# A change to a kernel

A Trainium2 kernel in raw Bass for eight cores. Each change is traced through the code before it is run; then its result is given, and at the end why.

## The inputs

From the reference program:

~~~python
kernel_name = 'mk_decoder_preln_d1_seqx_r4_030a76'
~~~

The reference program's inputs, by name, type and shape, before any split over the cores:

~~~text
x: float32 [8, 256, 256]
ctx_1024: float32 [8, 77, 256]
L0_attn_Wq: float32 [256, 256]
L0_attn_Wk: float32 [256, 256]
L0_attn_Wv: float32 [256, 256]
L0_attn_Wo: float32 [256, 256]
L0_xattn_Wq: float32 [256, 256]
L0_xattn_bq: float32 [256]
L0_xattn_Wk: float32 [256, 256]
L0_xattn_bk: float32 [256]
L0_xattn_Wv: float32 [256, 256]
L0_xattn_bv: float32 [256]
L0_xattn_Wo: float32 [256, 256]
L0_xattn_bo: float32 [256]
L0_ffn_w1: float32 [1024, 256]
L0_ffn_conv_w: float32 [1024, 1, 3]
L0_ffn_conv_b: float32 [1024]
L0_ffn_w2: float32 [256, 1024]
~~~

## The kernel

This version passes the check below. Parts that the changes do not touch are left out, as marked.

~~~python
from contextlib import ExitStack
import numpy as np
import concourse.bass as bass
from concourse import mybir
ALU = mybir.AluOpType
ACT = mybir.ActivationFunctionType
AX = mybir.AxisListType
F32 = mybir.dt.float32
BF16 = mybir.dt.bfloat16
NCORES = 8
P = 128
T, D = 256, 256
TT = T // P
DK = D // P
NH, HD = 16, 16
NS = 77
FH = 1024
NC = FH // P
ROW = 32
Q_NORM, K_NORM, INV_POS, INV_NEG = HD, HD + 1, HD + 2, HD + 3
DROWS = HD + 4
PAIRS = NH // 2
G = 4
NG = NH // G
GROUPS = TT * NG
CH = G * TT * P
L8 = P // HD
XB = G * NS
EPS = 1e-5
TINY = 1e-16
HUGE = 1e16
RMAX = 1e6
ROUND = 12582912.0
ONE_ROOT = (4, 5, 6, 7)
ACT_RELU = (0, 1)
POOL_SUMS = (0, 1, 2, 3)
IN_B = (1, 3, 5)
CONV_PAIRS = (0, 1)
SILU_ORDER = (0, 2, 3, 1)
POOL_YZ = (1,)
ACT_ZQ = 3
ZQ_ORDER = (0, 2, 3, 1)
TAPS = 3
def layer(nc, x, ctxT, wqk, wv, wo, xwq, xbqk, xwkv, xbv, xwo, xbo, w1, cw, cb, w2, ident_d, parity_d, out):
    with ExitStack() as stack:
        def sb(name, shape, dt=F32):
            return stack.enter_context(nc.sbuf_tensor(name, shape, dt))
        def ps(name, shape):
            return stack.enter_context(nc.psum_tensor(name, shape, F32))
        def sem(name):
            return stack.enter_context(nc.semaphore(name))
# ... lines 52 to 67 left out
        CW, CB = sb("CW", [P, NC, 3]), sb("CB", [P, NC])
        wsum, wmean, wrec = sb("wsum", [P, 2, 2]), sb("wmean", [P, 2]), sb("wrec", [P, 2])
        X = sb("X", [P, TT, D])
        XN = sb("XN", [P, TT, D])
        XNT = sb("XNT", [P, DK, T])
        NRM = sb("NRM", [P, TT, 2, NH])
        ONE_N, NOT0, INV = (sb(s, [P, TT, 2, NH]) for s in ("ONE_N", "NOT0", "INV"))
        OTHER = sb("OTHER", [P, 2, TT, NH])
        E = sb("E", [P, 3, TT, NH, ROW])
        QKT = sb("QKT", [P, NG, 2, T])
        INVT = sb("INVT", [P, NG, T])
        V = sb("V", [P, TT, NH, ROW])
        U = sb("U", [P, GROUPS, CH])
        S = sb("S", [P, GROUPS, CH])
        R1 = sb("R1", [P, GROUPS - len(ONE_ROOT), CH])
        SQ = R1[:, 0, :].rearrange("p (t s h d) -> p t s h d", t=TT, s=2, d=HD)
        OT = sb("OT", [P, TT, NG * P])
        RZ = sb("RZ", [P, TT, NH])
        Z = sb("Z", [P, TT, D])
        ZT = sb("ZT", [P, TT, DK, P])
        CT = sb("CT", [P, DK, NS])
        KX = sb("KX", [P, DK, 2, NS])
        VX = sb("VX", [NS, NH, ROW])
        X1B = sb("X1B", [P, TT, D])
        EXNT = sb("EXNT", [P, TT, DK, P])
        QX = sb("QX", [P, TT, DK, P])
        MX = sb("MX", [P, TT, NH])
        def late(first, n, form="p c -> p c", **sizes):
            place = E[:, :, :, :, :].rearrange("p s t h r -> p (s t h r)")
            return place[:, first:first + n].rearrange(form, **sizes)
        PX = R1[:, :, :].rearrange("p m c -> p (m c)")[:, 0:TT * NH * NS].rearrange("p (t h s) -> p t h s", t=TT, s=NS)
        PXT = sb("PXT", [NS, TT, NH, P])
        OX = late(0, L8 * P, "p (l t) -> p l t", l=L8)
        RX = sb("RX", [P, 2, 4, G])
        ZX = late(L8 * P, G * P, "p (j l d) -> p j l d", j=G, l=L8)
        ZXT = sb("ZXT", [P, DK, T])
        X2 = sb("X2", [P, TT, D])
        FXN = sb("FXN", [P, TT, D])
        XQT = sb("XQT", [P, DK, T], BF16)
# ... lines 107 to 109 left out
        HC = U[:, 0:3, :].rearrange("p m c -> p (m c)")[:, 0:NC * (T + 2)].rearrange("p (c t) -> p c t", c=NC)
        Y = S[:, 0:2, :].rearrange("p m c -> p (m c)").rearrange("p (c t) -> p c t", c=NC)
        HM = sb("HM", [P, TT, NC // 2])
        YZ = S[:, 2:4, :].rearrange("p m c -> p (m c)").rearrange("p (c t) -> p c t", c=NC)
        ZQ = U[:, 3, :].bitcast(BF16).rearrange("p (c t) -> p c t", c=NC)
        TAP = S[:, NG:NG + 2, :].rearrange("p m c -> p (m c)")[:, 0:TAPS * 2 * len(CONV_PAIRS) * P].rearrange("p (k c f) -> p k c f", k=TAPS, f=P)
        OUT = Z
        pA = ps("pA", [P, 4, 512])
        pB_banks = ps("pB", [P, 4, 512])
        pB = [pB_banks[:, i, :] for i in range(4)]
# ... lines 120 to 140 left out
        pv_full, ot_read, ob_full, rz_made, z_made, zT_full, zT_read, y_full = (
            sem(s) for s in ("pv_full", "ot_read", "ob_full", "rz_made", "z_made", "zT_full", "zT_read", "y_full"))
        x1b_made, exT_full, exT_read, qx_full, qx_read, sx_full, mx_made, sx_read, px_made = (
            sem(s) for s in ("x1b_made", "exT_full", "exT_read", "qx_full", "qx_read", "sx_full", "mx_made", "sx_read", "px_made"))
        pT_full, xo_full, ox_put, xb_full, rx_made, zx_made, zxT_full, yx_full, x2_made = (
            sem(s) for s in ("pT_full", "xo_full", "ox_put", "xb_full", "rx_made", "zx_made", "zxT_full", "yx_full", "x2_made"))
        am_made, iv_made, f_rounded, xq_full, xq_read, sr_full, sr_read = (
            sem(s) for s in ("am_made", "iv_made", "f_rounded", "xq_full", "xq_read", "sr_full", "sr_read"))
# ... lines 149 to 153 left out
        def y_bank(tt):
            return (pA[:, 0, 0:D], pB[1][:, 0:D])[tt]
        sources = (lambda tt: X[:, tt, :], y_bank, lambda tt: pA[:, tt, 0:D])
        for s, src, dst in zip("BEF", sources, (XN, XN, FXN)):
            norms[s] = dict(src=src, dst=dst, st=sb(s + "st", [P, TT, 6]), mv=sb(s + "mv", [P, TT, 2]),
                            ve=sb(s + "ve", [P, TT]), rs=sb(s + "rs", [P, TT]), stats=sem(s + "_stats"),
                            moments=sem(s + "_moments"), vareps=sem(s + "_vareps"), rstd=sem(s + "_rstd"), xn=sem(s + "_xn"))
        x_v = x.rearrange("b (t p) d -> p (b t) d", p=P)
        out_v = out.rearrange("b (t p) d -> p (b t) d", p=P)
        def flat(ap):
            return ap.rearrange("p a b -> p (a b)")
        def dve_stats(v, s, tt):
            n = norms[s]
            v.bn_stats(n["st"][:, tt, :], n["src"](tt)).then_inc(n["stats"], 1)
        def dve_variance(v, s, tts):
            n, a, m = norms[s], tts[0], tts[-1] + 1
            v.wait_ge(n["stats"], m)
            for tt in tts:
                v.bn_aggr(n["mv"][:, tt, :], n["st"][:, tt, :]).then_inc(n["moments"], 1)
            v.wait_ge(n["moments"], m)
            v.tensor_scalar(n["ve"][:, a:m], n["mv"][:, a:m, 1], EPS, None, ALU.add).then_inc(n["vareps"], len(tts))
        def dve_moments(v, s, tts):
            for tt in tts:
                dve_stats(v, s, tt)
            dve_variance(v, s, tts)
        def pool_rstd(g, s, tts):
            n, a, m = norms[s], tts[0], tts[-1] + 1
            g.wait_ge(n["vareps"], m)
            g.tensor_tensor(n["rs"][:, a:m], n["ve"][:, a:m], minus_half[:, a:m], ALU.pow).then_inc(n["rstd"], len(tts))
        def dve_normalise(v, s, tt):
            n = norms[s]
            v.wait_ge(n["rstd"], tt + 1)
            v.tensor_scalar(n["dst"][:, tt, :], n["src"](tt), n["mv"][:, tt, 0:1], n["rs"][:, tt:tt + 1],
                            ALU.subtract, ALU.mult).then_inc(n["xn"], 1)
        def pe_transposes(pe, bank, src, tt):
            for k in range(DK):
                last = pe.transpose(bank[:, k * P:(k + 1) * P], src[:, tt, k * P:(k + 1) * P], ident[:, :])
            return last
        def pe_warm(pe, n, bank, src):
            for _ in range(n):
                pe.matmul(bank, src[:, :], src[:, :].unsqueeze(1).broadcast_to([P, 4, P]), start=True, stop=True)
        def pe_xT(pe, tt):
            pe.wait_ge(norms["B"]["xn"], tt + 1)
            pe_transposes(pe, pB[tt], XN, tt).then_inc(xT_full, 1)
        def pe_qk(pe, k):
            pe.wait_ge(wqk_in[k], 16)
            for tt in range(TT):
                pe.wait_ge(xT_read, tt + 1)
                last = pe.matmul(pB[2 + tt][:, :], XNT[:, k, tt * P:(tt + 1) * P], Wqk[:, k, :], start=(k == 0), stop=(k == DK - 1))
                if k == DK - 1:
                    last.then_inc(qk_full, 1)
        def pe_v(pe):
            for tt in range(TT):
                for k in range(DK):
                    last = pe.matmul(pB[0][:, tt * D:(tt + 1) * D], XNT[:, k, tt * P:(tt + 1) * P], Wv[:, k, :], start=(k == 0), stop=(k == DK - 1))
            last.then_inc(v_full, 1)
        CHUNKS = [("QK", 0), ("INV", 0), ("QK", 1), ("QK", 2), ("INV", 1), ("QK", 3)]
        ACT_CHUNKS = (0, 3, 5)
        DVE_CHUNKS = (1, 2, 4)
        def chunk_read(pe, n):
            which = n in DVE_CHUNKS
            pe.wait_ge(eT_read[which], (ACT_CHUNKS, DVE_CHUNKS)[which].index(n) + 1)
        def chunk_bank(n):
            return pB[1 + (n + 1) % 3]
        def pe_eT(pe, n):
# ... lines 219 to 223 left out
            if n >= 3:
                chunk_read(pe, n - 3)
            bank = chunk_bank(n)
            parts = ((1, c), (0, c)) if what == "QK" else ((2, 2 * c), (2, 2 * c + 1))
            for i, (s, heads) in enumerate(parts):
                if n == 0 and s == 0:
                    pe.wait_ge(i_put, 4)
                for tt in range(TT):
                    o = (i * TT + tt) * P
                    last = pe.transpose(bank[:, o:o + P], E[:, s, tt, G * heads:G * (heads + 1), :].rearrange("p h r -> p (h r)"), ident[:, :])
            last.then_inc(eT_full, 1)
        def chunk_put(copy, n):
            what, c = CHUNKS[n]
            dst = QKT[:, c] if what == "QK" else INVT[:, 2 * c:2 * c + 2]
            return copy(dst.rearrange("p s t -> p (s t)"), chunk_bank(n)[:, :]).then_inc(eT_read[n in DVE_CHUNKS], 1)
        def group_banks(m):
            return pB_banks if m in IN_B else pA
        def pe_group(pe, m):
            qh, c = divmod(m, NG)
# ... lines 243 to 253 left out
            for left, first in ((QKT[:, c, 0], 0), (INVT[:, c], T)):
                for kt in range(TT):
                    for i in range(G):
                        rows, o = slice(ROW * i, ROW * i + DROWS), first + kt * P
                        last = pe.matmul(banks[:, i, o:o + P], left[rows, kt * P:(kt + 1) * P], QKT[rows, c, 1, qh * P:(qh + 1) * P], start=True, stop=True)
            last.then_inc(r_full, 1)
        def distances(m):
            return group_banks(m)[:, :, 0:T]
        def inverses(m):
            return group_banks(m)[:, :, T:2 * T]
# ... lines 264 to 272 left out
                for kt in range(TT):
                    last = pe.matmul(pB[0][ROW * i:ROW * (i + 1), g * P:(g + 1) * P], V[:, kt, G * g + i, :], w[:, i, kt, :],
                                     start=(kt == 0), stop=(kt == TT - 1))
            last.then_inc(pv_full, 1)
        def pe_ob(pe, tt):
            pe.wait_ge(ot_read, tt + 1)
            for g in range(NG):
                last = pe.transpose(pB[1 - tt][:, g * P:(g + 1) * P], OT[:, tt, g * P:(g + 1) * P], ident[:, :])
            last.then_inc(ob_full, 1)
        def pe_zT(pe, tt):
            pe.wait_ge(z_made, tt + 1)
            pe.wait_ge(*((w_mean, 1) if tt == 0 else (kv_read, 5)))
            pe_transposes(pe, pB[2 + tt][:, 0:D], Z, tt).then_inc(zT_full, 1)
        def pe_residual(pe, bank, src, tt):
            pe.matmul(bank, ident[:, :], src[:, tt, :], start=True, stop=False)
        def pe_y(pe, tt):
            pe.wait_ge(zT_read, tt + 1)
            for k in range(DK):
                last = pe.matmul(y_bank(tt), ZT[:, tt, k, :], Wo[:, k, :], start=False, stop=(k == DK - 1))
            last.then_inc(y_full, 1)
        def pe_kv(pe):
            pe.wait_ge(ctx_in, 16 * 5)
            pe.wait_ge(u_made, IN_B[-1] + 1)
            for o in range(DK):
                for k in range(DK):
                    pe.matmul(pB[3][:, o * NS:(o + 1) * NS], XWkv[:, k, o * P:(o + 1) * P], CT[:, k, :], start=(k == 0), stop=(k == DK - 1))
            for k in range(DK):
                last = pe.matmul(pB[3][0:NS, D:2 * D], CT[:, k, :], XWkv[:, k, D:2 * D], start=(k == 0), stop=(k == DK - 1))
            last.then_inc(kv_full, 1)
        def pe_wtot(pe):
            pe.wait_ge(w_abs, 4)
            pe.wait_ge(c_set, 4)
            pe.wait_ge(u_made, IN_B[-1] + 1)
            for n in range(2):
                last = pe.matmul(pB[2][:, 0:2], ones[:, :], wsum[:, n, :], start=(n == 0), stop=(n == 1))
            last.then_inc(w_tot, 1)
        def pe_exT(pe, tt):
            pe.wait_ge(norms["E"]["xn"], tt + 1)
            pe_transposes(pe, pB[2 + tt][:, 0:D], XN, tt).then_inc(exT_full, 1)
        def pe_qx(pe, tt):
            pe.wait_ge(exT_read, tt + 1)
            for o in range(DK):
                for k in range(DK):
                    last = pe.matmul(pB[2 + tt][:, D + o * P:D + (o + 1) * P], XWq[:, k, o * P:(o + 1) * P], EXNT[:, tt, k, :], start=(k == 0), stop=(k == DK - 1))
            last.then_inc(qx_full, 1)
        def pe_sx(pe, tt, b):
            pe.wait_ge(qx_read, DK * (tt + 1))
            if tt == 0:
                pe.wait_ge(x1b_made, 1)
                pe.wait_ge(kv_read, 5)
            else:
                pe.wait_ge(pT_read[b % 2], b // 2 + 1)
            rows = slice(ROW * b, ROW * (b + 1))
            for o in range(DK):
                last = pe.matmul(pA[:, b, o * 2 * NS:(o + 1) * 2 * NS], QX[rows, tt, o, :],
                                 KX[rows, o].rearrange("p e s -> p (e s)"), start=True, stop=True)
            last.then_inc(sx_full, 1)
        def pe_pT(pe, tt, b):
            pe.wait_ge(px_made, NG * tt + b + 1)
            for j in range(G):
                last = pe.transpose(pA[0:NS, b, j * P:(j + 1) * P], PX[:, tt, G * b + j, :], ident[:, :])
            last.then_inc(pT_full, 1)
        def pe_xo(pe, tt, b):
            pe.wait_ge(pT_read[b % 2], NG // 2 * tt + b // 2 + 1)
            if b == 0:
                pe.wait_ge(x1b_made, TT)
            if b == 0 and tt == 1:
                pe.wait_ge(ox_put, 2)
            for i in range(G):
                h = 8 * (i // 2) + 2 * b + i % 2
                g, j = divmod(h, G)
                bank = pB[1] if tt == 0 else pB[g // 2]
                last = pe.matmul(bank[ROW * j:ROW * (j + 1), g * P:(g + 1) * P], VX[:, h, :], PXT[:, tt, G * b + i, :], start=True, stop=True)
            last.then_inc(xo_full, 1)
        def pe_xb(pe, i):
            if i == 0:
                pe.wait_ge(ox_put, 6)
            for l in range(4):
                last = pe.transpose(pB[2 + i][:, l * P:(l + 1) * P], OX[:, 4 * i + l, :], ident[:, :])
            last.then_inc(xb_full, 1)
        def pe_zxT(pe):
            pe.wait_ge(zx_made, 2)
            pe.wait_ge(qx_read, DK * TT)
            for j in range(G):
                last = pe.transpose(pB[3 * (j // 2)][:, j % 2 * P:(j % 2 + 1) * P], ZX[:, j].rearrange("p l d -> p (l d)"), ident[:, :])
            last.then_inc(zxT_full, 1)
        def pe_yx(pe, tt):
            for k in range(DK):
                if tt == 0:
                    for read in zxT_read:
                        pe.wait_ge(read, k + 1)
                last = pe.matmul(pA[:, tt, 0:D], ZXT[:, k, tt * P:(tt + 1) * P], XWo[:, k, :], start=False, stop=(k == DK - 1))
            last.then_inc(yx_full, 1)
        def pe_xqT(pe, tt):
            pe.wait_ge(f_rounded, tt + 1)
            pe_transposes(pe, (pB[3], pB[0])[tt][:, 0:D], FXN, tt).then_inc(xq_full, 1)
        def pe_spread(pe, column, bank, full):
            for tt in range(TT):
                last = pe.matmul(bank[:, tt * P:(tt + 1) * P], column[:, tt:tt + 1].broadcast_to([P, P]), ident[:, :], start=True, stop=True)
            last.then_inc(full, 1)
        def pe_srow(pe):
            pe.wait_ge(iv_made, 1)
            pe_spread(pe, iv[:, 0], pB[1], sr_full)
        def pe_zrow(pe):
            pe.wait_ge(z_step, 2)
            pe_spread(pe, rc[:, 1], pB[1], zr_full)
            pe_spread(pe, rc[:, 1], pB[2], zr2_full)
        def pe_h(pe, i):
            if i == 0:
                pe.wait_ge(xq_read, TT)
                pe.wait_ge(w_ready, 1)
                pe.wait_ge(x2_made, TT)
            for c in (2 * i, 2 * i + 1):
                for k in range(DK):
                    last = pe.matmul(pA[:, i, (c % 2) * T:(c % 2 + 1) * T], W1[:, k, c * P:(c + 1) * P], XQT[:, k, :], start=(k == 0), stop=(k == DK - 1))
            last.then_inc(h_full, 1)
        def conv_bank(c):
            return pB[(2, 3, 0, 2)[c]][:, 0:T]
        def pe_conv(pe, c):
            i = c // 2
            pe.wait_ge(h_read, i + 1)
            if c == 3:
                pe.wait_ge(act_made, 1)
            pe.wait_ge(taps_made, TAPS)
            pe.wait_ge(edge_set, 1)
            for k in range(TAPS):
                last = pe.matmul(conv_bank(c), TAP[:, k, 2 * CONV_PAIRS.index(i) + c % 2, :], HC[:, c, k:k + T],
                                 start=(k == 0), stop=(k == TAPS - 1))
            last.then_inc(conv_full, 1)
        def pe_hT(pe, i):
            pe.wait_ge(h_read, i + 1)
            pe.wait_ge(act_made, 2 * SILU_ORDER.index(i) + 2)
            for tt in range(TT):
                for c in range(2):
                    last = pe.transpose(pA[:, i, (tt * 2 + c) * P:(tt * 2 + c + 1) * P], Y[:, 2 * i + c, tt * P:(tt + 1) * P], ident[:, :])
            last.then_inc(hT_full, 1)
        def pe_f(pe):
            pe.wait_ge(w_ready, 2)
            for i in range(NC // 2):
                if ZQ_ORDER[i] == ACT_ZQ:
                    pe.wait_ge(zq_made_a, 1)
                else:
                    pe.wait_ge(zq_made, DVE_ZQ.index(ZQ_ORDER[i]) + 1)
                chunks = (2 * ZQ_ORDER[i], 2 * ZQ_ORDER[i] + 1)
# ... lines 417 to 422 left out
        def dve_sum(v, tt):
            v.wait_ge(qk_sq, tt + 1)
            v.tensor_reduce(NRM[:, tt], SQ[:, tt], AX.X, ALU.add).then_inc(n_sum, 1)
        def qk_heads(tt):
            return pB[2 + tt][:, :].rearrange("p (s h d) -> p s h d", s=2, d=HD)
# ... lines 428 to 444 left out
        def dve_eT(v, n):
            v.wait_ge(eT_full, n + 1)
            chunk_put(v.tensor_copy, n)
        def group_of(place, m):
            return place[:, m, :].rearrange("p (i t) -> p i t", i=G)
        def dve_recip(v, m):
            v.wait_ge(r_full, m + 1)
            v.tensor_scalar(group_of(U, m), inverses(m), RMAX, -2.0, ALU.min, ALU.mult).then_inc(rm_made, 1)
        def dve_u(v, m):
            if m in ACT_RELU:
                v.wait_ge(d_made, ACT_RELU.index(m) + 1)
                v.scalar_tensor_tensor(out=group_of(U, m), in0=inverses(m), scalar=RMAX, in1=group_of(S, m),
                                       op0=ALU.min, op1=ALU.mult).then_inc(u_made, 1)
            else:
                v.wait_ge(rm_made, m - len(ACT_RELU) + 1)
                v.scalar_tensor_tensor(out=group_of(U, m), in0=distances(m), scalar=0.0, in1=group_of(U, m),
                                       op0=ALU.min, op1=ALU.mult).then_inc(u_made, 1)
        def dve_x(v, m):
            v.wait_ge(u_made, m + 1)
            v.scalar_tensor_tensor(out=S[:, m, :], in0=U[:, m, :], scalar=1.0, in1=U[:, m, :], op0=ALU.add, op1=ALU.mult).then_inc(u_x, 1)
        def dve_kv(v):
            v.wait_ge(kv_full, 1)
            for o in range(DK):
                for e in range(2):
                    v.tensor_scalar(KX[:, o, e, :], pB[3][:, o * NS:(o + 1) * NS], bqk[:, 1, o:o + 1], parity[:, e:e + 1], ALU.add, ALU.mult).then_inc(kv_read, 1)
            v.wait_ge(c_set, 3)
            v.tensor_tensor(VX[:, :, 0:HD], pB[3][0:NS, D:2 * D].rearrange("p (h d) -> p h d", d=HD),
                            bv[:, :].rearrange("p (h d) -> p h d", d=HD), ALU.add).then_inc(kv_read, 1)
        def dve_ot(v, tt):
            v.wait_ge(pv_full, NG * (tt + 1))
            v.tensor_copy(OT[:, tt, :], pB[0][:, :]).then_inc(ot_read, 1)
        def dve_z(v, tt):
            v.wait_ge(ob_full, tt + 1)
            o = pB[1 - tt][:, :].rearrange("p (h c) -> p h c", c=ROW)
            v.reciprocal(RZ[:, tt, :], o[:, :, HD]).then_inc(rz_made, 1)
            v.wait_ge(rz_made, tt + 1)
            v.tensor_tensor(Z[:, tt, :].rearrange("p (h d) -> p h d", d=HD), o[:, :, 0:HD],
                            RZ[:, tt, :].unsqueeze(2).broadcast_to([P, NH, HD]), ALU.mult).then_inc(z_made, 1)
        def dve_x1b(v, tt):
            v.wait_ge(late_in, 16 * 6)
            v.tensor_tensor(X1B[:, tt, :], norms["E"]["src"](tt), bo[:, :], ALU.add).then_inc(x1b_made, 1)
        def dve_zT(v, tt):
            v.wait_ge(zT_full, tt + 1)
            v.tensor_copy(flat(ZT[:, tt]), pB[2 + tt][:, 0:D]).then_inc(zT_read, 1)
        def dve_exT(v, tt):
            v.wait_ge(exT_full, tt + 1)
            v.tensor_copy(flat(EXNT[:, tt]), pB[2 + tt][:, 0:D]).then_inc(exT_read, 1)
        def dve_qx(v, tt):
            v.wait_ge(qx_full, tt + 1)
            for o in range(DK):
                v.tensor_scalar(QX[:, tt, o, :], pB[2 + tt][:, D + o * P:D + (o + 1) * P], bqk[:, 0, o:o + 1], None, ALU.add).then_inc(qx_read, 1)
        def dve_max(v, tt, b):
            v.wait_ge(sx_full, NG * tt + b + 1)
            s = pA[:, b, 0:XB].rearrange("p (h s) -> p h s", s=NS)
            v.tensor_reduce(MX[:, tt, G * b:G * (b + 1)], s, AX.X, ALU.max).then_inc(mx_made, 1)
        def dve_less_max(v, tt, b):
            s = pA[:, b, 0:XB].rearrange("p (h s) -> p h s", s=NS)
            v.wait_ge(mx_made, NG * tt + b + 1)
            v.tensor_tensor(PX[:, tt, G * b:G * (b + 1), :], s, MX[:, tt, G * b:G * (b + 1)].unsqueeze(2).broadcast_to([P, G, NS]),
                            ALU.subtract).then_inc(sx_read, 1)
        def dve_softmax(v, tt):
            for b in range(NG):
                dve_max(v, tt, b)
                if b:
                    dve_less_max(v, tt, b - 1)
            dve_less_max(v, tt, NG - 1)
        def dve_pT(v, tt, b):
            v.wait_ge(pT_full, NG * tt + b + 1)
            v.tensor_copy(flat(PXT[:, tt, G * b:G * (b + 1), :]), pA[0:NS, b, :]).then_inc(pT_read[b % 2], 1)
        def dve_zx(v, i):
            v.wait_ge(xb_full, i + 1)
            o = pB[2 + i][:, :].rearrange("p (l j c) -> p l j c", l=4, j=G)
            v.reciprocal(RX[:, i], o[:, :, :, HD]).then_inc(rx_made, 1)
            v.wait_ge(rx_made, i + 1)
            v.tensor_tensor(ZX[:, :, 4 * i:4 * i + 4, :].rearrange("p j l d -> p l j d"), o[:, :, :, 0:HD],
                            RX[:, i].unsqueeze(3).broadcast_to([P, 4, G, HD]), ALU.mult).then_inc(zx_made, 1)
        def dve_zxT(v):
            v.wait_ge(zxT_full, 1)
            zxT_put(v.tensor_copy, 1)
        def dve_centre(v, tt):
            n = norms["F"]
            v.wait_ge(n["moments"], tt + 1)
            v.tensor_scalar(n["dst"][:, tt, :], n["src"](tt), n["mv"][:, tt, 0:1], None, ALU.subtract).then_inc(n["xn"], 1)
        def act_centre(a, tt):
            n = norms["F"]
            a.wait_ge(n["moments"], tt + 1)
            a.activation(n["dst"][:, tt, :], n["src"](tt), ACT.Identity, scale=-1.0, bias=n["mv"][:, tt, 0:1]).then_inc(n["xn"], 1)
        def dve_absmax(v, tt):
            v.wait_ge(norms["F"]["xn"], tt + 1)
            v.tensor_reduce(am[:, 0, tt:tt + 1], FXN[:, tt, :], AX.X, ALU.max, apply_absolute_value=True).then_inc(am_made, 1)
        def dve_centre_x(v, tt):
            n = norms["B"]
            dve_stats(v, "B", tt)
            v.wait_ge(n["stats"], tt + 1)
            v.bn_aggr(n["mv"][:, tt, :], n["st"][:, tt, :]).then_inc(n["moments"], 1)
            v.wait_ge(n["moments"], tt + 1)
            v.tensor_scalar(XN[:, tt, :], X[:, tt, :], n["mv"][:, tt, 0:1], None, ALU.subtract).then_inc(n["xn"], 1)
        def dve_vareps_x(v):
            n = norms["B"]
            v.tensor_scalar(n["ve"][:, :], n["mv"][:, :, 1], EPS, None, ALU.add).then_inc(n["vareps"], TT)
        def dve_largest(v, tt):
            n = norms["F"]
            v.wait_ge(n["rstd"], tt + 1)
            v.wait_ge(am_made, tt + 1)
            v.tensor_scalar(ac[:, 0, tt:tt + 1], am[:, 0, tt:tt + 1], n["rs"][:, tt:tt + 1], 1e-5, ALU.mult, ALU.max).then_inc(f_step[tt], 1)
        def dve_largest_recip(v, tt):
            v.wait_ge(f_step[tt], 1)
            v.reciprocal(rc[:, 0, tt:tt + 1], ac[:, 0, tt:tt + 1]).then_inc(f_step[tt], 1)
        def dve_quant_scale(v, tt):
            v.wait_ge(f_step[tt], 2)
            v.tensor_scalar(sc[:, tt:tt + 1], rc[:, 0, tt:tt + 1], norms["F"]["rs"][:, tt:tt + 1], (127.0, -127.0)[tt], ALU.mult, ALU.mult).then_inc(f_step[tt], 1)
        def dve_quant(v, tt):
            v.wait_ge(f_step[tt], 3)
            v.tensor_scalar(FXN[:, tt, :], FXN[:, tt, :], sc[:, tt:tt + 1], ROUND, ALU.mult, ALU.add).then_inc(f_rounded, 1)
        def dve_unscale(v):
            v.tensor_scalar(iv[:, 0, :], ac[:, 0, :], wmean[:, 0:1], 1.0 / 127.0, ALU.mult, ALU.mult).then_inc(iv_made, 1)
        def dve_edges(v):
            v.wait_ge(pv_full, NG)
            v.memset(HC[:, :, 0:T + 2:T + 1], 0.0).then_inc(edge_set, 1)
        def dve_h(v, i):
            v.wait_ge(h_full, i + 1)
            if i == 0:
                v.wait_ge(sr_read, 1)
            v.tensor_tensor(HC[:, 2 * i:2 * i + 2, 1:T + 1], pA[:, i, :].rearrange("p (c t) -> p c t", c=2),
                            srow[:, :].unsqueeze(1).broadcast_to([P, 2, T]), ALU.mult).then_inc(h_read, 1)
        def dve_taps(v, i):
            v.wait_ge(edge_set, 1)
            for n, c in enumerate((2 * i, 2 * i + 1)):
                v.wait_ge(tap1, 2 * DVE_PAIRS.index(i) + n + 1)
                v.scalar_tensor_tensor(out=Y[:, c, :], in0=HC[:, c, 0:T], scalar=CW[:, c, 0:1], in1=Y[:, c, :], op0=ALU.mult, op1=ALU.add).then_inc(tap0, 1)
            for n, c in enumerate((2 * i, 2 * i + 1)):
                v.wait_ge(tap0, 2 * DVE_PAIRS.index(i) + n + 1)
                v.scalar_tensor_tensor(out=Y[:, c, :], in0=HC[:, c, 2:T + 2], scalar=CW[:, c, 2:3], in1=Y[:, c, :], op0=ALU.mult, op1=ALU.add).then_inc(tap2, 1)
        def dve_hm(v, i):
            v.wait_ge(hT_full, SILU_ORDER.index(i) + 1)
            v.tensor_reduce(HM[:, :, i], pA[:, i, :].rearrange("p (t c) -> p t c", t=TT), AX.X, ALU.max, apply_absolute_value=True).then_inc(hm_step, 1)
        def dve_quant2(v):
            v.wait_ge(hm_step, NC // 2)
            v.tensor_reduce(am[:, 1, :], HM[:, :, :], AX.X, ALU.max).then_inc(hm_made, 1)
            v.wait_ge(hm_made, 1)
            v.tensor_scalar(ac[:, 1, :], am[:, 1, :], 1e-5, 1.0 / 127.0, ALU.max, ALU.mult).then_inc(z_step, 1)
            v.wait_ge(z_step, 1)
            v.reciprocal(rc[:, 1, :], ac[:, 1, :]).then_inc(z_step, 1)
            v.tensor_scalar(iv[:, 1, :], ac[:, 1, :], wmean[:, 1:2], None, ALU.mult).then_inc(z_step, 1)
        def scale_y(e, i, row, done):
            e.tensor_tensor(YZ[:, 2 * i:2 * i + 2, :], Y[:, 2 * i:2 * i + 2, :], row.unsqueeze(1).broadcast_to([P, 2, T]), ALU.mult).then_inc(done, 1)
        def dve_zq(v, i):
            if i in POOL_YZ:
                v.wait_ge(yz_made_p, POOL_YZ.index(i) + 1)
            else:
                v.wait_ge(yz_made, DVE_YZ.index(i) + 1)
            v.tensor_scalar(flat(ZQ[:, 2 * i:2 * i + 2, :]), flat(YZ[:, 2 * i:2 * i + 2, :]), ROUND, ROUND, ALU.add, ALU.subtract).then_inc(zq_made, 1)
        def dve_out(v, tt):
            v.wait_ge(f_full, tt + 1)
            v.wait_ge(x2_made, tt + 1)
            v.wait_ge(z_step, 3)
            v.scalar_tensor_tensor(out=OUT[:, tt, :], in0=(pB[3], pB[0])[tt][:, 0:D], scalar=iv[:, 1, tt:tt + 1],
                                   in1=X2[:, tt, :], op0=ALU.mult, op1=ALU.add).then_inc(o_made, 1)
        def act_wsum(a, i, n):
            a.wait_ge(wst_in[i], 16)
            a.activation(S[:, NG + 2 * i + n, :], Wst[:, i, n * FH:(n + 1) * FH], ACT.Abs, accum_out=wsum[:, n, i:i + 1]).then_inc(w_abs, 1)
        def dve_wsum(v, i, n):
            v.wait_ge(wst_in[i], 16)
            v.tensor_reduce(wsum[:, n, i:i + 1], Wst[:, i, n * FH:(n + 1) * FH], AX.X, ALU.add, apply_absolute_value=True).then_inc(w_abs, 1)
        def dve_wmean(v):
            v.wait_ge(w_tot, 1)
            v.tensor_scalar(wmean[:, :], pB[2][:, 0:2], 1.0 / (D * FH), 1e-5, ALU.mult, ALU.max).then_inc(w_mean, 1)
            v.wait_ge(w_mean, 1)
            v.reciprocal(wrec[:, :], wmean[:, :]).then_inc(w_rec, 1)
        def pool_wround(g, i):
            g.wait_ge(w_rec, 1)
            g.tensor_scalar(Wst[:, i, :], Wst[:, i, :], wrec[:, i:i + 1], ROUND, ALU.mult, ALU.add).then_inc(w_scaled[i], 1)
        def dve_wcut(v, i, n):
            v.wait_ge(w_scaled[i], 1)
            half = Wst[:, i, n * FH:(n + 1) * FH]
            v.tensor_scalar(half, half, ROUND - 1.0, ROUND + 1.0, ALU.max, ALU.min).then_inc(w_cut[i], 1)
        def pool_wput(g, i):
            g.wait_ge(w_cut[i], 2)
            dst = (W1, W2)[i][:, :, :].rearrange("p a b -> p (a b)")
            g.tensor_scalar(dst, Wst[:, i, :], 1.0, -ROUND, ALU.mult, ALU.add).then_inc(w_ready, 1)
        def act_xT(a, tt):
            a.wait_ge(xT_full, tt + 1)
            a.activation(XNT[:, :, tt * P:(tt + 1) * P], pB[tt][:, 0:D].rearrange("p (k t) -> p k t", k=DK), ACT.Copy).then_inc(xT_read, 1)
        def act_sq(a, tt):
            a.wait_ge(qk_full, tt + 1)
            a.wait_ge(norms["B"]["rstd"], TT)
            a.activation(SQ[:, tt], qk_heads(tt), ACT.Square, scale=norms["B"]["rs"][:, tt:tt + 1]).then_inc(qk_sq, 1)
        def act_qk(a, tt):
            a.activation(E[:, 0:2, tt, :, 0:HD], qk_heads(tt), ACT.Identity, scale=norms["B"]["rs"][:, tt:tt + 1]).then_inc(qk_put, 1)
        def act_v(a):
            a.wait_ge(v_full, 1)
            a.wait_ge(c_set, 2)
            for tt in range(TT):
                last = a.activation(V[:, tt, :, 0:HD], pB[0][:, tt * D:(tt + 1) * D].rearrange("p (h d) -> p h d", d=HD), ACT.Identity,
                                    scale=norms["B"]["rs"][:, tt:tt + 1])
            last.then_inc(v_read, 1)
        def act_eT(a, n):
            a.wait_ge(eT_full, n + 1)
            chunk_put(lambda dst, src: a.activation(dst, src, ACT.Copy), n)
        def act_distances(a, m):
            a.wait_ge(r_full, m + 1)
            a.activation(group_of(S, m), distances(m), ACT.Relu, scale=-2.0).then_inc(d_made, 1)
        def act_root(a, m):
            if m in ONE_ROOT:
                a.wait_ge(u_x, ONE_ROOT.index(m) + 1)
                a.activation(S[:, m, :], S[:, m, :], ACT.Sqrt).then_inc(s_made, 1)
            else:
                a.wait_ge(u_made, m + 1)
                a.activation(S[:, m, :], U[:, m, :], ACT.Sqrt)
                a.activation(R1[:, m, :], U[:, m, :], ACT.Sqrt, bias=1.0).then_inc(s_made, 1)
        def act_ln(a, m, n):
            if m in POOL_SUMS:
                a.wait_ge(sum_made, POOL_SUMS.index(m + n - 1) + 1)
            else:
                a.wait_ge(last_sum_made, DVE_SUMS.index(m + n - 1) + 1)
            bias, scale = (1.0, 2.0) if m in ONE_ROOT else (0.0, 1.0)
            a.activation(S[:, m:m + n, :], U[:, m:m + n, :], ACT.Ln, bias=bias, scale=scale).then_inc(ln_made, n)
        def act_weights(a, m, n):
            a.wait_ge(ln_made, m + n)
            a.activation(U[:, m:m + n, :], S[:, m:m + n, :], ACT.Exp, scale=-1.0 if m in ONE_ROOT else -2.0).then_inc(w_made, n)
        def act_px(a, tt, b):
            a.wait_ge(sx_read, NG * tt + b + 1)
            p = PX[:, tt, G * b:G * (b + 1), :].rearrange("p h s -> p (h s)")
            a.activation(p, p, ACT.Exp, scale=HD ** -0.5).then_inc(px_made, 1)
        def act_ot(a, tt):
            a.wait_ge(pv_full, NG * (tt + 1))
            a.activation(OT[:, tt, :], pB[0][:, :], ACT.Copy).then_inc(ot_read, 1)
        def act_pT(a, tt, b):
            a.wait_ge(pT_full, NG * tt + b + 1)
            a.activation(flat(PXT[:, tt, G * b:G * (b + 1), :]), pA[0:NS, b, :], ACT.Copy).then_inc(pT_read[b % 2], 1)
        def xo_put(copy, tt, b, bank, gs):
            dst = OX[:, :, :].rearrange("p l (b g r) -> p b g r l", b=2, g=NG)[:, b, gs, tt * L8:(tt + 1) * L8, :]
            return copy(dst, bank.rearrange("p (g r b l) -> p b g r l", g=NG, b=2, l=L8)[:, b, gs]).then_inc(ox_put, 1)
        def act_xo(a, tt):
            a.wait_ge(xo_full, NG * (tt + 1))
            for b in range(2):
                xo_put(lambda dst, src: a.activation(dst, src, ACT.Copy), tt, b, pB[1 - tt], slice(0, (NG, 2)[tt]))
        def dve_xo(v):
            v.wait_ge(xo_full, NG * TT)
            for b in range(2):
                xo_put(v.tensor_copy, 1, b, pB[1], slice(2, NG))
        def zxT_put(copy, i):
            for k in range(DK):
                dst = ZXT[:, k, :].rearrange("p (g j r) -> p j g r", g=NG, j=G)[:, 2 * i:2 * i + 2]
                src = pB[3 * i][:, 0:2 * P].rearrange("p (j b g r) -> p b j g r", j=2, b=DK, g=NG)[:, k]
                copy(dst, src).then_inc(zxT_read[i], 1)
        def act_zxT(a):
            a.wait_ge(zxT_full, 1)
            zxT_put(lambda dst, src: a.activation(dst, src, ACT.Copy), 0)
        def act_x2(a, tt):
            a.wait_ge(norms["F"]["xn"], tt + 1)
            a.activation(X2[:, tt, :], norms["F"]["src"](tt), ACT.Copy).then_inc(x2_made, 1)
        def act_xqT(a, tt):
            a.wait_ge(xq_full, tt + 1)
            a.activation(XQT[:, :, tt * P:(tt + 1) * P], (pB[3], pB[0])[tt][:, 0:D].rearrange("p (k t) -> p k t", k=DK),
                         ACT.Identity, bias=minus_round[:, :]).then_inc(xq_read, 1)
        def act_row(a, full, bank, row, read):
            a.wait_ge(full, 1)
            a.activation(row[:, :], bank[:, 0:T], ACT.Copy).then_inc(read, 1)
        def act_tap1(a, i):
            a.wait_ge(h_read, i + 1)
            for c in (2 * i, 2 * i + 1):
                a.activation(Y[:, c, :], HC[:, c, 1:T + 1], ACT.Identity, bias=CB[:, c:c + 1], scale=CW[:, c, 1:2]).then_inc(tap1, 1)
        def act_zq(a):
            i = ACT_ZQ
            a.wait_ge(yz_made, DVE_YZ.index(i) + 1)
            a.activation(YZ[:, 2 * i:2 * i + 2, :], YZ[:, 2 * i:2 * i + 2, :], ACT.Identity, bias=plus_round[:, :]).then_inc(yz_rounded, 1)
            a.wait_ge(yz_rounded, 1)
            a.activation(ZQ[:, 2 * i:2 * i + 2, :], YZ[:, 2 * i:2 * i + 2, :], ACT.Identity, bias=minus_round[:, :]).then_inc(zq_made_a, 1)
        def act_silu(a, i):
            if i in CONV_PAIRS:
                for c in (2 * i, 2 * i + 1):
                    a.wait_ge(conv_full, 2 * CONV_PAIRS.index(i) + c % 2 + 1)
                    a.activation(Y[:, c, :], conv_bank(c), ACT.Silu, bias=CB[:, c:c + 1]).then_inc(act_made, 1)
            else:
                a.wait_ge(tap2, 2 * DVE_PAIRS.index(i) + 2)
                y = flat(Y[:, 2 * i:2 * i + 2, :])
                a.activation(y, y, ACT.Silu).then_inc(act_made, 2)
        def add_roots(e, m, made):
            e.wait_ge(s_made, m + 1)
            a, b = (U, S) if m in ONE_ROOT else (S, R1)
            e.tensor_tensor(U[:, m, :], a[:, m, :], b[:, m, :], ALU.add).then_inc(made, 1)
        def pool_taps(g):
            g.wait_ge(w_made, NG + 2)
            g.wait_ge(late_in, 16 * 6)
            n = 2 * len(CONV_PAIRS)
            for k in range(TAPS):
                g.tensor_tensor(TAP[:, k], ident[:, :].unsqueeze(1).broadcast_to([P, n, P]), CW[:, 0:n, k].unsqueeze(2).broadcast_to([P, n, P]), ALU.mult).then_inc(taps_made, 1)
        def out_half(e, tt):
            e.wait_ge(o_made, tt + 1)
            e.dma_start(out_v[:, tt, :], OUT[:, tt, :]).then_inc(out_done, 16)
        block = stack.enter_context(nc.Block())
        DVE_SUMS = [m for m in range(GROUPS) if m not in POOL_SUMS]
        halves = range(TT)
        DVE_PAIRS = [i for i in range(NC // 2) if i not in CONV_PAIRS]
        DVE_YZ = [0, ACT_ZQ, 2]
        DVE_ZQ = [i for i in ZQ_ORDER if i != ACT_ZQ]
        @block.sync
        def _(sp):
            sp.dma_start(X[:, :, :], x_v).then_inc(x_in, 16)
            sp.dma_start(ident[:, :], ident_d).then_inc(id_in, 16)
            for k in range(DK):
                sp.dma_start(Wqk[:, k, :], wqk[k * P:(k + 1) * P, :]).then_inc(wqk_in[k], 16)
            sp.dma_start(Wv[:, :, :], wv.rearrange("(k p) o -> p k o", p=P)).then_inc(wv_in, 16)
            sp.dma_start(Wst[:, 0, :].rearrange("p (k o) -> p k o", k=DK), w1.rearrange("(k p) o -> p k o", p=P)).then_inc(wst_in[0], 16)
            sp.dma_start(Wst[:, 1, :].rearrange("p (k o) -> p k o", k=NC), w2.rearrange("(k p) o -> p k o", p=P)).then_inc(wst_in[1], 16)
            for dst, src in ((CT[:, :, :], ctxT.rearrange("b (k p) s -> p (b k) s", p=P)),
                             (XWkv[:, :, :], xwkv.rearrange("(k p) o -> p k o", p=P)),
                             (bqk[:, :, :], xbqk), (bv[:, :], xbv.partition_broadcast(NS)), (parity[:, :], parity_d)):
                sp.dma_start(dst, src).then_inc(ctx_in, 16)
            for dst, src in ((Wo[:, :, :], wo.rearrange("(k p) o -> p k o", p=P)),
                             (XWq[:, :, :], xwq.rearrange("(k p) o -> p k o", p=P)),
                             (XWo[:, :, :], xwo.rearrange("(k p) o -> p k o", p=P)),
                             (bo[:, :], xbo.partition_broadcast(P)), (CW[:, :, :], cw), (CB[:, :], cb)):
                sp.dma_start(dst, src).then_inc(late_in, 16)
            out_half(sp, 0)
            sp.wait_ge(out_done, 16 * TT)
# ... lines 762 to 767 left out
            g.wait_ge(e_set, 1)
            g.memset(E[:, 1, :, :, INV_POS:DROWS], 0.0).then_inc(e_set, 1)
            pool_rstd(g, "B", (0, 1))
            g.wait_ge(norms["B"]["xn"], TT)
            g.memset(V[:, :, :, HD:ROW], 1.0).then_inc(c_set, 1)
            g.memset(VX[:, :, HD:ROW], 1.0).then_inc(c_set, 1)
            g.memset(ones[:, :], 1.0).then_inc(c_set, 1)
            g.memset(minus_round[:, :], -ROUND).then_inc(c_set, 1)
            g.memset(plus_round[:, :], ROUND).then_inc(c_set, 1)
            g.wait_ge(id_in, 16)
            g.tensor_copy(ident_b[:, :], ident[:, :]).then_inc(id_made, 1)
            for m in POOL_SUMS:
                add_roots(g, m, sum_made)
            pool_rstd(g, "E", (0,))
            g.wait_ge(last_sum_made, len(DVE_SUMS))
            for i in range(2):
                pool_wround(g, i)
            pool_taps(g)
            pool_rstd(g, "E", (1,))
            g.wait_ge(w_cut[1], 2)
            for i in range(2):
                pool_wput(g, i)
            for tt in halves:
                pool_rstd(g, "F", (tt,))
            g.wait_ge(zr_read, 1)
            for i in POOL_YZ:
                scale_y(g, i, zrow[:, :], yz_made_p)
        @block.scalar
        def _(a):
            a.preload_act_table(ACT.Sqrt)
            for tt in halves:
                act_xT(a, tt)
            for tt in halves:
                act_sq(a, tt)
            for tt in halves:
                act_qk(a, tt)
            act_v(a)
            act_eT(a, 0)
            for n in range(2):
                act_wsum(a, 0, n)
            act_distances(a, 0)
            act_eT(a, 3)
            act_eT(a, 5)
            act_wsum(a, 1, 0)
            act_distances(a, 1)
            for m in range(NG):
                act_root(a, m)
            a.preload_act_table_set("natural_log_exp_and_others")
            for m in (0, 2):
                act_ln(a, m, 2)
                act_weights(a, m, 2)
            a.preload_act_table(ACT.Sqrt)
            for m in range(NG, 2 * NG):
                act_root(a, m)
            a.preload_act_table_set("natural_log_exp_and_others")
            act_ln(a, NG, 2)
            act_weights(a, NG, 2)
            act_ln(a, NG + 2, 2)
            for m in (NG + 2, NG + 3):
                act_weights(a, m, 1)
            act_ot(a, 1)
            for bs in ((0, 1), (2, 3)):
                for b in bs:
                    act_px(a, 0, b)
                for b in bs:
                    act_pT(a, 0, b)
            act_xo(a, 0)
            for b in range(NG):
                act_px(a, 1, b)
            for b in range(1, NG, 2):
                act_pT(a, 1, b)
            act_xo(a, 1)
            act_zxT(a)
            a.preload_act_table(ACT.Silu)
            act_x2(a, 0)
            act_centre(a, 1)
            act_x2(a, 1)
            for tt in halves:
                act_xqT(a, tt)
            act_row(a, sr_full, pB[1], srow, sr_read)
            for i in DVE_PAIRS:
                act_tap1(a, i)
            for i in SILU_ORDER:
                act_silu(a, i)
            act_row(a, zr2_full, pB[2], zrow, zr_read)
            act_zq(a)
            out_half(a, 1)
        @block.vector
        def _(v):
            v.wait_ge(x_in, 16)
            for tt in halves:
                dve_centre_x(v, tt)
            dve_vareps_x(v)
            for tt in halves:
                dve_sum(v, tt)
            dve_norms(v)
            dve_eT(v, 1)
            dve_eT(v, 2)
            dve_eT(v, 4)
            dve_u(v, 0)
            dve_wsum(v, 1, 1)
            for m in range(1, GROUPS - 1):
                if m not in ACT_RELU:
                    dve_recip(v, m)
                dve_u(v, m)
            for m in ONE_ROOT[:-1]:
                dve_x(v, m)
            dve_recip(v, GROUPS - 1)
            dve_u(v, GROUPS - 1)
            dve_wmean(v)
            dve_x(v, GROUPS - 1)
            dve_ot(v, 0)
            add_roots(v, NG, last_sum_made)
            add_roots(v, NG + 1, last_sum_made)
            dve_z(v, 0)
            add_roots(v, NG + 2, last_sum_made)
            dve_zT(v, 0)
            add_roots(v, NG + 3, last_sum_made)
            v.wait_ge(y_full, 1)
            dve_moments(v, "E", (0,))
            dve_x1b(v, 0)
            dve_normalise(v, "E", 0)
            dve_exT(v, 0)
            dve_kv(v)
            dve_qx(v, 0)
            dve_max(v, 0, 0)
            dve_max(v, 0, 1)
            dve_z(v, 1)
            dve_less_max(v, 0, 0)
            dve_zT(v, 1)
            dve_less_max(v, 0, 1)
            dve_max(v, 0, 2)
            dve_less_max(v, 0, 2)
            v.wait_ge(y_full, TT)
            dve_moments(v, "E", (1,))
            dve_x1b(v, 1)
            dve_max(v, 0, 3)
            dve_normalise(v, "E", 1)
            dve_less_max(v, 0, 3)
            dve_exT(v, 1)
            for n in range(2):
                dve_wcut(v, 0, n)
            dve_qx(v, 1)
            dve_wcut(v, 1, 0)
            dve_softmax(v, 1)
            dve_wcut(v, 1, 1)
            for b in range(0, NG, 2):
                dve_pT(v, 1, b)
            dve_edges(v)
            dve_xo(v)
            for i in range(2):
                dve_zx(v, i)
            dve_zxT(v)
            v.wait_ge(yx_full, 1)
            dve_stats(v, "F", 0)
            dve_variance(v, "F", (0,))
            dve_centre(v, 0)
            v.wait_ge(yx_full, TT)
            dve_stats(v, "F", 1)
            dve_absmax(v, 0)
            dve_variance(v, "F", (1,))
            dve_largest(v, 0)
            dve_largest_recip(v, 0)
            dve_absmax(v, 1)
            dve_quant_scale(v, 0)
            dve_largest(v, 1)
            dve_quant(v, 0)
            dve_largest_recip(v, 1)
            dve_quant_scale(v, 1)
            dve_quant(v, 1)
            dve_unscale(v)
            for i in range(NC // 2):
                dve_h(v, i)
            for i in DVE_PAIRS:
                dve_taps(v, i)
            for i in SILU_ORDER:
                dve_hm(v, i)
            dve_quant2(v)
            v.wait_ge(zr_full, 1)
            scale_y(v, 0, pB[1][:, 0:T], yz_made)
            dve_zq(v, 0)
            scale_y(v, ACT_ZQ, pB[1][:, 0:T], yz_made)
            scale_y(v, 2, pB[1][:, 0:T], yz_made)
            dve_zq(v, 2)
            dve_zq(v, 1)
            for tt in halves:
                dve_out(v, tt)
        @block.tensor
        def _(pe):
            pe.wait_ge(id_in, 16)
            for tt in halves:
                pe_xT(pe, tt)
            for k in range(DK):
                pe_qk(pe, k)
            pe.wait_ge(wv_in, 16)
            pe_v(pe)
            pe_eT(pe, 0)
            pe_eT(pe, 1)
            pe_group(pe, 0)
            for n in range(2, len(CHUNKS)):
                pe_eT(pe, n)
            for m in range(1, GROUPS):
                pe_group(pe, m)
            pe_wtot(pe)
            for m in range(NG):
                pe_pv(pe, m)
            pe_kv(pe)
            pe_ob(pe, 0)
            pe.wait_ge(u_made, GROUPS)
            pe.wait_ge(late_in, 16 * 6)
            pe_residual(pe, y_bank(0), X, 0)
            pe_zT(pe, 0)
            pe_y(pe, 0)
            pe_residual(pe, y_bank(1), X, 1)
            pe_pv(pe, NG)
            pe_exT(pe, 0)
            pe_pv(pe, NG + 1)
            pe_qx(pe, 0)
            pe_pv(pe, NG + 2)
            pe_pv(pe, NG + 3)
            for b in range(NG):
                pe_sx(pe, 0, b)
            pe_ob(pe, 1)
            pe_zT(pe, 1)
            pe_y(pe, 1)
            for b in range(NG - 1):
                pe_pT(pe, 0, b)
            pe_exT(pe, 1)
            pe_pT(pe, 0, NG - 1)
            for b in (0, 1):
                pe_xo(pe, 0, b)
            pe_qx(pe, 1)
            for b in (2, 3):
                pe_xo(pe, 0, b)
            for b in range(NG):
                pe_sx(pe, 1, b)
            for b in range(NG):
                pe_pT(pe, 1, b)
            for b in range(NG):
                pe_xo(pe, 1, b)
            for i in range(2):
                pe_xb(pe, i)
            pe.wait_ge(x1b_made, TT)
            for read in pT_read:
                pe.wait_ge(read, TT * NG // 2)
            for tt in halves:
                pe_residual(pe, pA[:, tt, 0:D], X1B, tt)
            pe_zxT(pe)
            for tt in halves:
                pe_yx(pe, tt)
            pe_warm(pe, 7, pA[:, 3, :], ident_b)
            pe_xqT(pe, 0)
            pe_xqT(pe, 1)
            pe_srow(pe)
            for i in range(NC // 2):
                pe_h(pe, i)
            for c in range(3):
                pe_conv(pe, c)
            for i in SILU_ORDER[:2]:
                pe_hT(pe, i)
            pe_conv(pe, 3)
            for i in SILU_ORDER[2:]:
                pe_hT(pe, i)
            pe_warm(pe, 3, pB[3][:, :], ident_b)
            pe_zrow(pe)
            pe_warm(pe, 2, pB[3][:, :], ident_b)
            pe_f(pe)
def kernel(**inputs):
    import concourse.bacc as bacc
    from concourse.bass_utils import run_bass_kernel_spmd
    g = {k: np.asarray(v) for k, v in inputs.items()}
    feature = np.arange(P)
    shared = {
        "wqk": np.concatenate([g["L0_attn_Wq"].T, g["L0_attn_Wk"].T], 1),
        "wv": g["L0_attn_Wv"].T,
        "wo": g["L0_attn_Wo"].T,
        "xwq": g["L0_xattn_Wq"],
        "xbqk": np.stack([g["L0_xattn_bq"].reshape(DK, P).T, g["L0_xattn_bk"].reshape(DK, P).T], 1),
        "xwkv": np.concatenate([g["L0_xattn_Wk"], g["L0_xattn_Wv"]], 1),
        "xbv": g["L0_xattn_bv"],
        "xwo": g["L0_xattn_Wo"],
        "xbo": g["L0_xattn_bo"],
        "w1": g["L0_ffn_w1"].T,
        "cw": g["L0_ffn_conv_w"].reshape(NC, P, 3).transpose(1, 0, 2),
        "cb": g["L0_ffn_conv_b"].reshape(NC, P).T,
        "w2": g["L0_ffn_w2"].T,
        "ident": np.eye(P, dtype=np.float32),
        "parity": np.stack([(feature // HD) % 2 == e for e in range(2)], 1).astype(np.float32),
    }
    per_core = []
    for b in range(NCORES):
        mine = {"x": g["x"][b:b + 1], "ctxT": g["ctx_1024"][b:b + 1].transpose(0, 2, 1)} | shared
        per_core.append({f"in_{name}": np.ascontiguousarray(a) for name, a in mine.items()})
    nc = bacc.Bacc("TRN2", target_bir_lowering=False, num_devices=NCORES)
    args = [nc.dram_tensor(name, a.shape, mybir.dt.from_np(a.dtype), kind="ExternalInput").ap() for name, a in per_core[0].items()]
    args.append(nc.dram_tensor("out", (1, T, D), F32, kind="ExternalOutput").ap())
    layer(nc, *args)
    r = run_bass_kernel_spmd(nc, per_core, core_ids=list(range(NCORES)))
    return np.concatenate([r.results[b]["out"] for b in range(NCORES)], 0)
~~~

## The check

Each version is built for the chip and then run in the instruction-level simulator with its race detector on. The run must end, and the outputs must be finite and agree with the reference within bounds. A version can fail by a data race, a semaphore race, a deadlock, NaN or inf, wrong values, a read of memory that it has not written, or a refusal by the build. The simulator fills memory that was never written with NaN and refuses most reads of bytes that still belong to an earlier tile.

## Change 1, to the kernel above

~~~diff
--- before.py
+++ after.py
@@ -336,17 +336,16 @@
             pe.wait_ge(pT_read[b % 2], NG // 2 * tt + b // 2 + 1)
             if b == 0:
                 pe.wait_ge(x1b_made, TT)
-            if b == 0 and tt == 1:
-                pe.wait_ge(ox_put, 2)
+                pe.wait_ge(qx_read, DK * TT)
             for i in range(G):
                 h = 8 * (i // 2) + 2 * b + i % 2
                 g, j = divmod(h, G)
-                bank = pB[1] if tt == 0 else pB[g // 2]
+                bank = pB[2 * (1 - tt) + g // 2]
                 last = pe.matmul(bank[ROW * j:ROW * (j + 1), g * P:(g + 1) * P], VX[:, h, :], PXT[:, tt, G * b + i, :], start=True, stop=True)
             last.then_inc(xo_full, 1)
         def pe_xb(pe, i):
             if i == 0:
-                pe.wait_ge(ox_put, 6)
+                pe.wait_ge(ox_put, 8)
             for l in range(4):
                 last = pe.transpose(pB[2 + i][:, l * P:(l + 1) * P], OX[:, 4 * i + l, :], ident[:, :])
             last.then_inc(xb_full, 1)
@@ -678,11 +677,11 @@
         def act_xo(a, tt):
             a.wait_ge(xo_full, NG * (tt + 1))
             for b in range(2):
-                xo_put(lambda dst, src: a.activation(dst, src, ACT.Copy), tt, b, pB[1 - tt], slice(0, (NG, 2)[tt]))
-        def dve_xo(v):
-            v.wait_ge(xo_full, NG * TT)
+                xo_put(lambda dst, src: a.activation(dst, src, ACT.Copy), tt, b, pB[2 * (1 - tt)], slice(0, 2))
+        def dve_xo(v, tt):
+            v.wait_ge(xo_full, NG * (tt + 1))
             for b in range(2):
-                xo_put(v.tensor_copy, 1, b, pB[1], slice(2, NG))
+                xo_put(v.tensor_copy, tt, b, pB[2 * (1 - tt) + 1], slice(2, NG))
         def zxT_put(copy, i):
             for k in range(DK):
                 dst = ZXT[:, k, :].rearrange("p (g j r) -> p j g r", g=NG, j=G)[:, 2 * i:2 * i + 2]
@@ -831,11 +830,11 @@
                     act_px(a, 0, b)
                 for b in bs:
                     act_pT(a, 0, b)
-            act_xo(a, 0)
             for b in range(NG):
                 act_px(a, 1, b)
             for b in range(1, NG, 2):
                 act_pT(a, 1, b)
+            act_xo(a, 0)
             act_xo(a, 1)
             act_zxT(a)
             a.preload_act_table(ACT.Silu)
@@ -913,8 +912,9 @@
             dve_wcut(v, 1, 1)
             for b in range(0, NG, 2):
                 dve_pT(v, 1, b)
+            dve_xo(v, 0)
             dve_edges(v)
-            dve_xo(v)
+            dve_xo(v, 1)
             for i in range(2):
                 dve_zx(v, i)
             dve_zxT(v)
@@ -990,17 +990,16 @@
             pe_ob(pe, 1)
             pe_zT(pe, 1)
             pe_y(pe, 1)
-            for b in range(NG - 1):
+            for b in (0, 1):
                 pe_pT(pe, 0, b)
             pe_exT(pe, 1)
-            pe_pT(pe, 0, NG - 1)
-            for b in (0, 1):
-                pe_xo(pe, 0, b)
+            pe_pT(pe, 0, 2)
             pe_qx(pe, 1)
-            for b in (2, 3):
-                pe_xo(pe, 0, b)
+            pe_pT(pe, 0, 3)
             for b in range(NG):
                 pe_sx(pe, 1, b)
+            for b in range(NG):
+                pe_xo(pe, 0, b)
             for b in range(NG):
                 pe_pT(pe, 1, b)
             for b in range(NG):
~~~

### Trace

1. The diff, hunk by hunk.
 - `pe_xo`: drops the wait `ox_put` 2, adds `qx_read >= DK * TT` = 4 at b = 0, and selects the bank as `pB[2 * (1 - tt) + g // 2]`.
 - `pe_xb`: waits `ox_put` 8 instead of 6.
 - `act_xo`: reads `pB[2 * (1 - tt)]`, g 0 and 1, for either tt. `dve_xo` takes tt and reads `pB[2 * (1 - tt) + 1]`, g 2 and 3.
 - ACT queue: `act_xo(a, 0)` moves behind `act_px(a, 1, b)` and `act_pT(a, 1, b)`.
 - DVE queue: `dve_xo(v, 0)` before `dve_edges`, `dve_xo(v, 1)` after.
 - PE queue: pT(0,0), pT(0,1), exT(1), pT(0,2), qx(1), pT(0,3), sx(1,0..3), xo(0,0..3), pT(1,0..3), xo(1,0..3), xb.

2. Do the new banks match between writer and readers? For b = 0, i = 0..3 gives h = 0, 1, 8, 9, so g = 0, 0, 2, 2 and j = 0, 1, 0, 1. For b = 3, h = 6, 7, 14, 15, so g = 1, 1, 3, 3 and j = 2, 3, 2, 3. Over b all sixteen (g, j) pairs occur once. With tt = 0, g 0–1 go to pB[2] columns 0–255 and g 2–3 to pB[3] columns 256–511. With tt = 1 the banks are pB[0] and pB[1]. ACT reads pB[2] then pB[0] with `slice(0, 2)`; DVE reads pB[3] then pB[1] with `slice(2, NG)`. Every column read was written, on all 128 partitions (four blocks of ROW = 32).

3. Shapes of the copies. `xo_put` source is "p (g r b l)" with g = 4, b = 2, l = 8, so r = 8; after `[:, b, gs]` it is [P, 2, 8, 8]. The destination has r = 16, cut to `tt * L8:(tt + 1) * L8` = 8, giving [P, 2, 8, 8]. The four calls per tt cover b in {0, 1} and g in {0..3}, and the two tt cover r, so OX is filled exactly once with no overlap between ACT and DVE. Both engines may read PSUM and write SBUF.

4. Can xo(0) overwrite pB[2] or pB[3] while something still reads them? The users before it are these.
 - wtot in pB[2], read by `dve_wmean`: `pe_zT(0)` waits `(w_mean, 1)`.
 - K/V in pB[3], read by `dve_kv`: `pe_zT(1)` waits `(kv_read, 5)`.
 - zT in both: `pe_y` waits `zT_read`.
 - exT in both: `pe_qx` waits `exT_read, tt + 1`.
 - qx in both: `dve_qx` increments `qx_read` DK = 2 times per tt, 4 in all, and xo waits for 4.
 The total of four cannot be reached with one read outstanding. pB[3] is the delicate one, because qx(1) lies in it; qx(1) now precedes xo(0) on PE and its reads are covered by the new wait.

5. With `ox_put` 2 removed, can xo(1) hit pB[1] too early? Formerly tt = 0 also used pB[1], and that wait guarded `act_xo(0)`. Now `act_xo(0)` and `dve_xo(0)` read pB[2] and pB[3], so they touch neither bank that xo(1) writes. Other readers of pB[1]: `dve_z(0)`, closed by `z_made` 1 in `pe_zT(0)`; y_bank(1), read by the statistics, `dve_x1b(1)` and `dve_normalise(E, 1)`. The last is issued after `x1b_made` reaches 2, so that wait alone would leave it open. `pe_exT(1)` waits `norms["E"]["xn"]` for 2 and precedes xo on PE, which closes it.

6. pB[0] for xo(1): O-transposes of tt = 1 lie there and `dve_z(1)` reads them; `pe_zT(1)` waits `z_made` 2. The OT copies of pB[0] are counted by `ot_read`, waited for 2 in `pe_ob(1)`. `pe_pv` is partly left out, but it is unchanged and earlier.

7. Bank conflicts. While ACT reads pB[2] and DVE pB[3], PE runs pT(1) in pA and xo(1) in pB[0] and pB[1]. Later ACT reads pB[0] and DVE pB[1], and the next PE work on pB is xb in pB[2] and pB[3]. No two engines share a bank. The Trainium skill's PSUM page says any two engines on one bank and quadrant collide, reads included; splitting g by bank avoids that between ACT and DVE.

8. Is 8 the right total for xb? Each put increments by one: ACT 2 + 2, DVE 2 + 2. Two engines feed `ox_put`, but 8 is the whole total, so no subset of increments can meet it. It covers every OX write and all reads of pB[2] and pB[3] before xb overwrites them. `pe_zxT` then uses pB[0] and pB[3]: pB[0] reads are inside the 8, and pB[3]'s xb reads are covered by `zx_made` 2.

9. Could the reordered PE queue deadlock? pT(0,2) needs `px_made` 3, from `dve_less_max(0, 2)`, which DVE runs before `y_full` 2; y(1) precedes it on PE. exT(1) needs xn 2, from y(1) and Pool's rstd, with no need of pT(0,2). qx(1) needs `exT_read` 2; DVE issues that after `dve_less_max(0, 3)`, whose scores came from sx(0,3). pT(0,3) needs `px_made` 4, from ACT's px(0,3), which stands before ACT's pT(0,2). sx(1,2) needs `pT_read[0]` 2, from ACT's tt = 0 copies, none behind act_xo.

10. The later part: xo(0) needs only earlier `pT_read`, `x1b_made` 2 and `qx_read` 4. pT(1,0) needs `px_made` 5; ACT reaches px(1,0) without any xo now. DVE reaches `dve_pT(1, 0)` after `dve_wcut(1, 1)`, which waits on Pool's `w_scaled[1]`, issued by Pool before its `w_cut` wait. ACT's pT(1,1) and pT(1,3) need `pT_full` 6 and 8. xo(1,1) needs `pT_read[1]` 3, from ACT's pT(1,1), ahead of `act_xo(0)`. `dve_xo(0)` needs `xo_full` 4, already issued. No cycle.

11. Can `pT_read[0]` be met by the wrong engine? ACT makes counts 1 and 2, DVE 3 and 4. DVE's first requires `pT_full` 5, hence pT(1,0), which PE issues after sx(1,2) has waited for 2. The order is fixed.

12. SBUF effects. sx(1,b) overwrites pA bank b after its `pT_read` wait; pT(1,b) overwrites it after `px_made`, hence after `sx_read`. PX and PXT are split by tt, so ACT's earlier px(1) meets no tt = 0 reader. OX lies over E; DVE's first OX write waits `xo_full` 4, and that PE instruction is far behind the E transposes, whose results were read and used to reach it. `dve_edges` writes U space, disjoint from OX.

13. Weighing: no fault was found. The riskiest access is xo(0) writing pB[3] over qx(1), closed by `pe.wait_ge(qx_read, DK * TT)`; next is xb over pB[2] and pB[3], closed by `pe.wait_ge(ox_put, 8)`. The forecast is that the version passes.

Verdict before the run: it passes the check (chance of passing: 94 in 100).

### Result

The version passed the check. It also gave the right result on a Trainium2 chip.

## Why change 1 passed

A near version failed with a data race:

~~~text
PsumBankConflict: PSUM bank conflict (core 0): Activation READ(pB) and the earlier DVE READ(pB) both use PSUM bank 6, partitions 0-31, and nothing orders them: the earlier instruction is DVE instruction #99 and engine Activation is only synchronized with DVE instructions through #95.
Prior Instruction I-463 : DVE TensorCopy wait:S[xo_full]>=4 out=[dt.float32@E_set:[[3072, 128], [16, 4], [1, 8], [128, 8]]] in=[dt.float32@pB_set+1024:[[2048, 128], [16, 32], [1, 8]]]  update:S[ox_put]++1
[cut]
~~~

From that version to this one:

~~~diff
--- before.py
+++ after.py
@@ -337,15 +337,14 @@
             if b == 0:
                 pe.wait_ge(x1b_made, TT)
-            if b == 0 and tt == 0:
-                pe.wait_ge(qx_read, DK)
+                pe.wait_ge(qx_read, DK * TT)
             for i in range(G):
                 h = 8 * (i // 2) + 2 * b + i % 2
                 g, j = divmod(h, G)
-                bank = pB[2] if tt == 0 else pB[g // 2]
+                bank = pB[2 * (1 - tt) + g // 2]
                 last = pe.matmul(bank[ROW * j:ROW * (j + 1), g * P:(g + 1) * P], VX[:, h, :], PXT[:, tt, G * b + i, :], start=True, stop=True)
             last.then_inc(xo_full, 1)
         def pe_xb(pe, i):
             if i == 0:
-                pe.wait_ge(ox_put, 6)
+                pe.wait_ge(ox_put, 8)
             for l in range(4):
                 last = pe.transpose(pB[2 + i][:, l * P:(l + 1) * P], OX[:, 4 * i + l, :], ident[:, :])
@@ -678,10 +677,10 @@
         def act_xo(a, tt):
             a.wait_ge(xo_full, NG * (tt + 1))
-            for b in range(2)[tt - 1:]:
-                xo_put(lambda dst, src: a.activation(dst, src, ACT.Copy), tt, b, pB[2 - 2 * tt], slice(0, (NG, 2)[tt]))
+            for b in range(2):
+                xo_put(lambda dst, src: a.activation(dst, src, ACT.Copy), tt, b, pB[2 * (1 - tt)], slice(0, 2))
         def dve_xo(v, tt):
             v.wait_ge(xo_full, NG * (tt + 1))
-            for b in range(1 + tt):
-                xo_put(v.tensor_copy, tt, b, pB[2 - tt], slice(2 * tt, NG))
+            for b in range(2):
+                xo_put(v.tensor_copy, tt, b, pB[2 * (1 - tt) + 1], slice(2, NG))
         def zxT_put(copy, i):
             for k in range(DK):
~~~

The easiest place to break is the drain of the tt = 0 products, now shared by ACT and DVE with no wait between them. Both start on `xo_full` 4. What keeps them apart is `bank = pB[2 * (1 - tt) + g // 2]` with matching reads: ACT takes `pB[2 * (1 - tt)]` with `slice(0, 2)`, and DVE takes `pB[2 * (1 - tt) + 1]` with `slice(2, NG)`. At tt = 0 that is pB[2] against pB[3]; at tt = 1 it is pB[0] against pB[1].

The near version put all of tt = 0 in pB[2] and split it by b: `range(1 + tt)` gave DVE b = 0, and `range(2)[tt - 1:]` gave ACT b = 1, all four g each. The message prints DVE's read at `pB_set+1024`, which is pB[2], bank 6, with `xo_full`>=4, against an unordered ACT read of that bank.

The rule comes from the message and the Trainium skill's PSUM page: two engines on one bank and quadrant collide, reads included, even at disjoint columns.

Using pB[3] at tt = 0 also needs the reads of qx(1), which lies there, to be over. `pe.wait_ge(qx_read, DK * TT)` says so, but it is redundant in this queue: `pe_sx(pe, 1, b)` stands before xo(0) on PE and already waits for `qx_read` 4. Four puts per tt make `ox_put` 8 the full total. Runs with a smaller count: not run.

The trace in hindsight. The forecast was right. Step 7 decided it: g is split by bank, so ACT and DVE never read one bank together in these puts.

Step 4 is false where it says "The users before it are these": the Q/K products, the E transposes of `chunk_bank` and groups 1, 3 and 5 used pB[2] and pB[3] too. They are closed earlier; for the groups, `pe_wtot` waits `u_made` 6. Step 5's list of other readers of pB[1] is short in the same way: it omits xT(1), two of the E transposes and the same groups, all closed earlier. Steps 4 and 13 credit the new `qx_read` wait with closing qx(1) and miss that sx(1,b), ahead of xo(0) on PE, had already waited for the same count.

The remaining counts hold on recount: `qx_read` 4, `ox_put` 8, `pT_full` 6 and 8, `pT_read[1]` 3. Step 6 leans partly on the left-out part of `pe_pv`. The pass settles that the reordered queues do not deadlock in the simulator, and the stated chip run gave the right result.

To carry over. When a PSUM drain is divided between ScalarE and VectorE without a wait between them, check that the division falls on bank or quadrant boundaries, not merely on columns, and that the newly used bank's earlier readers are waited for.
